# A change to a kernel

A Trainium2 kernel in raw Bass. Each change is traced through the code before it is run; then its result is given, and at the end why.

## The inputs

From the reference program:

~~~python
kernel_name = 'mk_xattn_ffn_d1_seqx_r4_0ca18f'
~~~

The reference program's inputs, by name, type and shape:

~~~text
x: float32 [16, 128, 1024]
ctx_4096: float32 [16, 128, 1024]
L0_xattn_Wq: float32 [512, 128]
L0_xattn_Wk: float32 [512, 128]
L0_xattn_Wv: float32 [512, 128]
L0_xattn_Wo: float32 [128, 512]
L0_xattn_bo: float32 [128]
L0_xattn_g: float32 [1, 128, 1]
L0_ffn_Wq: float32 [64, 1024]
L0_ffn_Wr: float32 [48, 64]
L0_ffn_aux_keys: float32 [256, 64]
L0_ffn_aux_values: float32 [256, 1024]
L0_ffn_Wvd: float32 [64, 1024]
L0_ffn_Wvu: float32 [1024, 64]
L0_ffn_Wu1: float32 [256, 1024]
L0_ffn_bu1: float32 [256]
L0_ffn_Wu2: float32 [1, 256]
L0_ffn_bu2: float32 [1]
L0_ffn_gate_w1: float32 []
L0_ffn_gate_bias: float32 []
L0_ffn_log_rel: float32 [256]
~~~

## The kernel

This version passes the check below. Parts that the changes do not touch are left out, as marked.

~~~python
import concourse.bass as bass
from concourse import mybir
from contextlib import ExitStack
F32 = mybir.dt.float32
F32R = mybir.dt.float32r
ALU = mybir.AluOpType
ACT = mybir.ActivationFunctionType
AX = mybir.AxisListType.X
P = 128
B = 16
C = 128
N = 1024
H, DH = 8, 64
HD = H * DH
T = HD // P
J = N // P
HALF = N // 2
PAIR = 2 * H
EARLY = 8
YB = 4
BY_VECTOR = (4, 8, 12, 13, 14, 15)
BLK = 32
QUAD = P // BLK
MOVED = 16 * QUAD * QUAD
LN_EPS = 1e-5
NORM_FLOOR = 1e-24
BOT, RDIM, NSLOT, TOPK, VB = 64, 48, 256, 8, 64
UH = N // 4
UQ = UH + BOT
FAR = 3.0e38
TAU_LOW, TAU_HIGH, EARLY_EXIT = 0.5, 2.0, 0.05
def wait(engine, sem, value):
    if value > 0:
        engine.wait_ge(sem, value)
def place(h):
    return (h % 2) * (H // 2) + h // 2
def attention_ffn_kernel(nc, x, ctx_rows, ctx_cols, WqT_raw, WkT_raw, Wv_rows, WoT_rows, bo_row, g_col, Wuq_cols,
# ... lines 38 to 40 left out
    with ctx:
        def sb(name, shape, dt=F32, scope=ctx):
            return scope.enter_context(nc.sbuf_tensor(name, shape, dt))
        def sem(name):
            return ctx.enter_context(nc.semaphore(name))
# ... lines 46 to 52 left out
        VV = sb("VV", [P, NSLOT // P, P])
        with ExitStack() as whole:
            scoreB = sb("scoreB", [P, 2 * NSLOT], scope=whole)
        score_lo = sb("score_lo", [P, 2 * NSLOT], F32R)
# ... lines 57 to 59 left out
        o_sb = sb("o_sb", [P, 2, J, C])
# ... lines 61 to 71 left out
        l2 = sb("l2", [P, J])
        rn = sb("rn", [P, J])
# ... lines 74 to 78 left out
        l2c = sb("l2c", [P, J])
# ... lines 80 to 87 left out
        kt = sb("kt", [P, T, N], scope=att)
# ... lines 89 to 91 left out
        ekT = sb("ekT", [P, T, QUAD, J * BLK], scope=att)
        ctxT = sb("ctxT", [P, 2, J, C], scope=att)
# ... lines 94 to 101 left out
        valuesT = stage2[:, 0:2 * N].rearrange("p (j s) -> p j s", j=J)
        WvdT = stage2[:, 2 * N:2 * N + HD].rearrange("p (j d) -> p j d", j=J)
        keysT = stage2[0:BOT, 2 * N + HD:2 * N + HD + NSLOT]
        WrT = stage2[0:BOT, 3 * N:3 * N + RDIM]
        Wr_in = stage2[0:RDIM, 3 * N + 64:3 * N + 64 + BOT]
        rkT = stage2[0:RDIM, 3 * N + 256:3 * N + 256 + NSLOT]
        ffn = ExitStack()
        Wuq_in = sb("Wuq_in", [P, J, UQ], scope=ffn)
        WuqT = [sb(f"WuqT{s}", [P, J, UQ], F32R, ffn) for s in ("_hi", "_lo")]
# ... lines 111 to 115 left out
        hT = [sb(f"hT{s}", [P, 2, J, C], F32R, ffn) for s in ("_hi", "_lo")]
        Wu2 = sb("Wu2", [P, UH], scope=ffn)
        units = sb("units", [P, 2, UH], scope=ffn)
        query_hi = sb("query_hi", [P, B, C], F32R, ffn)
# ... lines 120 to 134 left out
        replaced = sb("replaced", [P, NSLOT], scope=ffn)
        score_hi = sb("score_hi", [P, 2 * NSLOT], F32R, ffn)
        logits = sb("logits", [P, 2, NSLOT], scope=ffn)
        nlmax = sb("nlmax", [P, 2], scope=ffn)
        w_sb = sb("w_sb", [P, 2, NSLOT], scope=ffn)
# ... lines 140 to 142 left out
        wT = sb("wT", [P, 2, NSLOT // P, C], scope=ffn)
# ... lines 144 to 155 left out
        ob = ps("ob", [P, HALF])
# ... lines 157 to 159 left out
        def unit_psum(b):
            return gm if b < EARLY else turn[:, b % 2 * HALF:(b % 2 + 1) * HALF]
        def early_step(b, i):
            return 4 * (b - B - 1) + i
        small = [gm[:, :], ob[:, :]]
        w_psum = turn[:, 0:NSLOT]
# ... lines 166 to 168 left out
        def query_psum(b):
            return q_slot[:, b % 2 * HALF:b % 2 * HALF + P] if b >= B - 2 else small[b % 2][:, 0:P]
        def queries(b):
            if b == B:
                return range(B - 2, B)
            return range(2 * (b - EARLY - 1), 2 * (b - EARLY))
# ... lines 175 to 185 left out
        log_rel_in = sem("log_rel_in")
# ... lines 187 to 199 left out
        vv_prod = sem("vv_prod")
        vv_copied = sem("vv_copied")
        rk_prod = sem("rk_prod")
        rk_copied = sem("rk_copied")
        b1_prod = sem("b1_prod")
        score_ready = sem("score_ready")
# ... lines 206 to 214 left out
        ctx_hi_done = sem("ctx_hi_done")
        ctx_lo_done = sem("ctx_lo_done")
        k_prod = sem("k_prod")
        k_max = sem("k_max")
# ... lines 219 to 224 stand in the diff
        g_copied = sem("g_copied")
        m_prod = sem("m_prod")
        mt_copied = sem("mt_copied")
        mt_biased = sem("mt_biased")
# ... lines 229 to 263 left out
        hT_hi_done = sem("hT_hi_done")
        hT_lo_done = sem("hT_lo_done")
# ... lines 266 to 268 left out
        rows_T = sem("rows_T")
        query_hi_done = sem("query_hi_done")
        query_done = sem("query_done")
        score_split = sem("score_split")
# ... lines 273 to 295 left out
        y_ready = sem("y_ready")
        y_last = sem("y_last")
        block = ctx.enter_context(nc.Block())
        PERIODS = B + 3
# ... lines 300 to 305 stand in the diff
                wait(sp, ctx_hi_done, b)
                wait(sp, ctx_lo_done, b)
                sp.dma_start(ctx_in[:, :], ctx_rows[b]).then_inc(ctx_loaded, 16)
            def load_ctxT(b):
                wait(sp, g_prod, 2 * (b - 1))
                sp.dma_start(ctxT[:, b % 2, :, :], ctx_cols[b]).then_inc(ctxT_in[b % 2], 16)
            def load_x(b):
                sp.dma_start(X[:, b, :], x[b]).then_inc(x_in[b % 2], 16)
            def move_k(b, half):
# ... lines 315 to 321 stand in the diff
            sp.dma_start(WkT_in, WkT_raw).then_inc(k_weights_in, 16)
            load_ctx(0)
            load_x(0)
            sp.dma_start(WqT_in, WqT_raw).then_inc(q_weights_in, 16)
            sp.dma_start(Wv_in, Wv_rows).then_inc(head_weights_in, 16)
            sp.dma_start(WoT_in, WoT_rows).then_inc(head_weights_in, 16)
# ... lines 328 to 330 left out
            sp.dma_start(ident[:, :], identity).then_inc(ident_in, 16)
            sp.dma_start(bo_bc[:, :], bo_row.broadcast_to([P, C])).then_inc(side_in, 16)
            sp.dma_start(g_in[:, :], g_col).then_inc(side_in, 16)
            load_ctxT(1)
            for b in range(B):
                if 2 <= b + 1 < B:
                    load_x(b + 1)
                move_k(b, 0)
                if b >= 2:
                    load_ctxT(b)
                if 2 <= b + 2 < B:
# ... lines 342 to 348 stand in the diff
            sp.wait_ge(g_prod, 2 * B)
            sp.wait_ge(m_prod, B)
            for src, dst in ((Wu2_row.broadcast_to([P, UH]), Wu2[:, :]),
                             (bu2_row.broadcast_to([P, 1]), bu2[:, :]),
                             (gate_w_row.broadcast_to([P, 1]), gate_w[:, :]),
                             (gate_b_row.broadcast_to([P, 1]), gate_b[:, :])):
                sp.dma_start(dst, src).then_inc(ffn_in, 16)
            sp.dma_start(WvuT_in[:, :], WvuT_raw).then_inc(wvu_in, 16)
            for b in range(B):
                if b in BY_VECTOR:
                    for n, cols in enumerate(last_parts(b)):
                        sp.wait_ge(y_last, own(b) + n)
                        sp.dma_start(out[b][:, cols], y_out[:, b % YB, cols]).then_inc(out_stored[b % YB], 16)
                else:
                    sp.wait_ge(y_ready, own(b))
                    sp.dma_start(out[b], y_out[:, b % YB, :]).then_inc(out_stored[b % YB], 16)
            for k in range(YB):
                sp.wait_ge(out_stored[k], 16 * (B // YB + (k == YB - 1)))
        @block.tensor
        def _(pe):
# ... lines 369 to 372 left out
            def k_tile(b, i):
                pe.wait_ge(ctx_lo_done, b + 1)
                wait(pe, k_exp, 4 * b + i - (b == 0))
                for n in range(2):
                    cols = slice(n * HALF, (n + 1) * HALF)
                    last = product(k_psum(b, i)[:, cols], [w[:, i * P:(i + 1) * P] for w in WkT],
                                   [ctx_hi[:, b % 2, cols], ctx_lo[:, b % 2, cols]])
                last.then_inc(k_prod, 1)
            def q_pair(b, i):
                pe.wait_ge(x_split, b + 1)
                wait(pe, q_sub, 4 * b + i)
                for n in range(2):
                    rows = slice((2 * i + n) * P, (2 * i + n + 1) * P)
                    last = product(q_slot[:, n * HALF:(n + 1) * HALF],
                                   [xn_hi[:, b % 2, rows], xn_lo[:, b % 2, rows]], [w[:, :] for w in WqT])
                last.then_inc(q_prod, 1)
            def q_turn(b, i):
                pe.wait_ge(q_mul, 4 * b + i + 1)
                for t in range(T):
                    for n in range(2):
                        last = nc.tensor.transpose(turn[:, (2 * t + n) * P:(2 * t + n + 1) * P],
                                                   qs_sb[:, i % 2, n * HALF + t * P:n * HALF + (t + 1) * P],
                                                   ident[:, :])
# ... lines 396 to 402 stand in the diff
                cols = slice(half * 2 * P, (half + 1) * 2 * P)
                for j in js:
                    last = nc.tensor.matmul(gm[:, cols], ctxT[:, b % 2, j, :], ekT[:, 2 * half:2 * half + 2, :, j * BLK:(j + 1) * BLK],
                                            start=(j == 0), stop=(j == J - 1))
                if js[-1] == J - 1:
                    last.then_inc(g_prod, 1)
            def m_product(b):
                pe.wait_ge(g_copied, b + 1)
                for h in range(H):
                    r = DH * (h % 2)
                    last = nc.tensor.matmul(gm[r:r + DH, (h // 2) * C:(h // 2 + 1) * C],
                                            g_sb[:, h * DH:(h + 1) * DH], U[:, place(h), :], start=True, stop=True)
                last.then_inc(m_prod, 1)
            def o_pair(b, i):
                pe.wait_ge(q_copied, 4 * b + i + 1)
                if i == 0:
                    pe.wait_ge(mt_biased, b + 1)
                    if b == 0:
                        pe.wait_ge(score_ready, 2)
                if i % 2 == 0:
                    wait(pe, o_copied, 2 * b + i // 2)
                for j in (2 * i, 2 * i + 1):
                    for t in range(T):
                        last = nc.tensor.matmul(ob[:, (j % 4) * C:(j % 4 + 1) * C],
                                                q_hd[:, t, j * P:(j + 1) * P], mt_sb[:, b % 2, t, :],
                                                start=(t == 0), stop=(t == T - 1))
                last.then_inc(o_prod, 1)
            def o_turn(b):
                pe.wait_ge(o_scaled, b + 1)
                for j in range(J):
                    last = nc.tensor.transpose(turn[:, j * P:(j + 1) * P], o_sb[:, b % 2, j, :], ident[:, :])
                last.then_inc(o_T, 1)
            def head_products():
                pe.wait_ge(head_weights_in, 16 * 2)
                for h in range(H):
                    r = DH * (h % 2)
# ... lines 439 to 451 stand in the diff
                pe.wait_ge(rk_copied, 1)
                nc.tensor.matmul(ob[0:BOT, 0:NSLOT], Wr_in, rkT, start=True, stop=True).then_inc(b1_prod, 1)
            def h_transpose(b, k):
                pe.wait_ge(h_done, b + 1)
                wait(pe, hT_hi_done, b - 1)
                wait(pe, hT_lo_done, b - 1)
                for j in range(J):
                    last = nc.tensor.transpose(slot[k][:, j * P:(j + 1) * P], hbuf[:, k, j * P:(j + 1) * P],
                                               ident[:, :])
                last.then_inc(h_T, 1)
            def hidden_products(b, k):
                pe.wait_ge(hT_hi_done, b + 1)
                pe.wait_ge(hT_lo_done, b + 1)
                before = b if b < EARLY else b - 1
# ... lines 466 to 468 left out
                for j in range(J):
                    for n, (a, c) in enumerate(((0, 0), (1, 0), (0, 1))):
                        last = nc.tensor.matmul(dst[:, 0:UQ], hT[a][:, k, j, :], WuqT[c][:, j, :],
                                                start=(j == 0 and n == 0), stop=(j == J - 1 and n == 2))
                last.then_inc(units_prod, 1)
            def query_transpose(b, k):
                pe.wait_ge(rows_copied, max(b, EARLY - 1) + 1)
                wait(pe, query_done, b - 1)
                nc.tensor.transpose(query_psum(b), q_rows[:, b, :], ident[:, :]).then_inc(rows_T, 1)
# ... lines 478 to 486 stand in the diff
                        [score_hi[:, :], score_lo[:, :]]).then_inc(scores, 1)
            def hidden_step(b):
                if b == EARLY + 5:
                    pe.wait_ge(logsum_done, 1)
                    pe.wait_ge(query_done, 2 * (b - EARLY - 1))
# ... lines 492 to 496 left out
                if b < B:
                    if b == 0:
                        pe.wait_ge(mt_copied, B)
                        pe.wait_ge(wuq_hi, 1)
# ... lines 501 to 509 stand in the diff
                    if b == EARLY + 1:
                        pe.wait_ge(units_biased, EARLY)
                        pe.wait_ge(o_copied, 2 * B)
                        pe.wait_ge(query_ones, 1)
                    if b == EARLY + 5:
# ... lines 515 to 520 stand in the diff
                    for n in range(2, 4):
                        score(n)
            copies = {q_turn: (q_copied, 4), o_turn: (x1_done, 1)}
            used = []
# ... lines 525 to 528 left out
                used.append((user, copies[user][1] * b + i + 1))
            pe.wait_ge(k_weights, 2)
            for b in range(PERIODS):
                p, o, e = b - 1, b - 2, b - 3
# ... lines 533 to 538 stand in the diff
                            pe.wait_ge(u_done, 1)
                            pe.wait_ge(ident_in, 16)
                        take_turn(q_turn, qb, qi)
                        q_turn(qb, qi)
                    if has(p):
                        if p == 0 and i == 0:
# ... lines 545 to 559 stand in the diff
                    if has(e) and i == 2:
                        take_turn(o_turn, e)
                        o_turn(e)
                    if has(o):
                        o_pair(o, i)
# ... lines 565 to 572 stand in the diff
                        h_transpose(0, 0)
                    if early_step(b, i) >= 0:
                        hidden_step(early_step(b, i))
            for b in range(EARLY, B + 1):
                hidden_step(b)
            def w_transpose(b, k):
                pe.wait_ge(w_done, b + 1)
                wait(pe, wT_copied, b)
                for s in range(NSLOT // P):
                    last = nc.tensor.transpose(w_psum[:, s * C:(s + 1) * C], w_sb[:, k, s * P:(s + 1) * P],
                                               ident[:, :])
                last.then_inc(w_T, 1)
            def z_product(b, k):
                pe.wait_ge(wT_copied, b + 1)
                wait(pe, z_split, b)
                for s in range(NSLOT // P):
                    last = nc.tensor.matmul(z_psum, VV[:, s, :], wT[:, k, s, :], start=(s == 0),
                                            stop=(s == NSLOT // P - 1))
                last.then_inc(z_prod, 1)
            def f_product(b, k):
                pe.wait_ge(z_split, b + 1)
                if b == 0:
                    pe.wait_ge(logits_ready, 2)
                if b == 1:
                    pe.wait_ge(query_done, B)
                if b >= 2:
                    pe.wait_ge(y_last if b - 2 in BY_VECTOR else f_scaled, own(b - 2))
                for n in range(2):
                    cols = slice(n * HALF, (n + 1) * HALF)
                    nc.tensor.matmul(slot[k][:, cols], zT[:, k, :], WvuT_hi[:, cols], start=True, stop=False)
                    last = nc.tensor.matmul(slot[k][:, cols], zT[:, k, :], WvuT_lo[:, cols], start=False, stop=True)
                last.then_inc(f_prod, 1)
            pe.wait_ge(units_biased, B)
            pe.wait_ge(rows_copied, B)
            pe.wait_ge(wvu_hi, 1)
            pe.wait_ge(wvu_lo, 1)
# ... lines 609 to 620 stand in the diff
                act.wait_ge(ctx_loaded, 16 * (b + 1))
                wait(act, k_prod, 4 * (b - 1))
                nc.scalar.copy(ctx_hi[:, b % 2, :], ctx_in[:, :]).then_inc(ctx_hi_done, 1)
            def x_layernorm(b):
# ... lines 625 to 629 left out
            def x_high(b):
                act.wait_ge(x_norm, b + 1)
                wait(act, q_prod, 4 * (b - 1))
                nc.scalar.copy(xn_hi[:, b % 2, :], xn[:, :]).then_inc(x_hi, 1)
            def k_exponential(b, i):
                act.wait_ge(k_max, 4 * b + i + 1)
                wait(act, k_T, 4 * b + i - 1)
                wait(act, krec_done, b - 1)
                nc.scalar.activation(ek[:, i % 2, :], k_psum(b, i)[:, :], ACT.Exp, bias=nkm[:, i:i + 1],
                                     accum_out=ksum[:, b % 2, i:i + 1]).then_inc(k_exp, 1)
            def g_copy(b):
                act.wait_ge(g_prod, 2 * (b + 1))
                wait(act, m_prod, b)
                nc.scalar.copy(g_sb[:, :], gm[:, :]).then_inc(g_copied, 1)
# ... lines 644 to 646 left out
            def q_copy(b, i):
                act.wait_ge(q_T, 4 * b + i + 1)
                wait(act, o_prod, 4 * (b - 1) + i + 1)
                nc.scalar.copy(q_hd[:, :, 2 * i * P:2 * (i + 1) * P],
                               turn[:, :].rearrange("p (t n) -> p t n", t=T)).then_inc(q_copied, 1)
            def o_copy(b, half):
                act.wait_ge(o_prod, 4 * b + 2 * (half + 1))
                wait(act, o_T, b - 1)
                wait(act, l2_sum, 2 * b)
                nc.scalar.copy(o_sb[:, b % 2, 4 * half:4 * half + 4, :],
                               ob[:, :].rearrange("p (j c) -> p j c", c=C)).then_inc(o_copied, 1)
            def o_square(b, half):
                act.wait_ge(o_copied, 2 * b + half + 1)
                wait(act, rn_pow, b)
                wait(act, o_T, b)
                for j in range(4 * half, 4 * half + 4):
                    last = nc.scalar.activation(o_sb[:, (b + 1) % 2, j, :], o_sb[:, b % 2, j, :], ACT.Square,
                                                accum_out=l2[:, j:j + 1])
                last.then_inc(l2_sum, 1)
            def mt_scale(b):
# ... lines 667 to 669 left out
                for t in range(T):
                    last = nc.scalar.mul(mt_sb[:, b % 2, t, :], gm[:, t * C:(t + 1) * C], kscale[:, t:t + 1])
                last.then_inc(mt_copied, 1)
# ... lines 673 to 678 left out
            def hT_high(b, k):
                act.wait_ge(h_T, b + 1)
                wait(act, units_prod, b - 1)
                nc.scalar.copy(hT[0][:, k, :, :], slot[k][:, :].rearrange("p (j c) -> p j c", j=J)).then_inc(hT_hi_done, 1)
            def unit_gelu(b, k):
                act.wait_ge(units_biased, b + 1)
                nc.scalar.activation(units[:, k, :], units[:, k, :], ACT.Gelu_apprx_tanh).then_inc(gelu_done, 1)
            def unit_sum(b, k):
# ... lines 687 to 692 stand in the diff
                    act.wait_ge(m_prod, B)
                    hT_high(0, 0)
                if b + 1 < B:
                    hT_high(b + 1, (b + 1) % 2)
                if has(b - 1):
                    unit_gelu(b - 1, (b - 1) % 2)
                if b + 2 < B:
                    h_scale(b + 2, b % 2)
                if b == EARLY + 3:
                    act.wait_ge(varh_step, 2)
# ... lines 703 to 708 stand in the diff
                nc.scalar.copy(weights[0][:, :], raw).then_inc(done, 1)
# ... lines 710 to 716 stand in the diff
                    if i == 0 and has(o):
                        mt_scale(o)
                    if i == 0 and has(e):
                        o_copy(e, 1)
                    if i == 2 and has(o):
                        o_copy(o, 0)
# ... lines 723 to 731 stand in the diff
                        if qb == 0 and qi == 0:
                            act.wait_ge(k_weights, 2)
                            act.wait_ge(q_weights, 2)
                        q_copy(qb, qi)
                    if i == 0 and has(e):
                        o_square(e, 1)
                    if i == 3 and has(o):
                        o_square(o, 0)
# ... lines 740 to 764 stand in the diff
                    if b == B and i == 2:
                        act.wait_ge(wuq_in, 16)
# ... lines 767 to 773 stand in the diff
                        hidden_step(early_step(b, i))
            for b in range(EARLY, B + 1):
                hidden_step(b)
            def softmax_exp(b, k):
# ... lines 778 to 781 left out
            def wT_copy(b, k):
                act.wait_ge(w_T, b + 1)
                wait(act, z_prod, b - 1)
                nc.scalar.copy(wT[:, k, :, :].rearrange("p s c -> p (s c)"), w_psum).then_inc(wT_copied, 1)
            def zT_copy(b, k):
                act.wait_ge(z_prod, b + 1)
                wait(act, f_prod, b - 1)
                nc.scalar.copy(zT[:, k, :], z_psum).then_inc(z_copied, 1)
# ... lines 790 to 794 left out
            for i in range(1, B + 2):
                if has(i - 1):
# ... lines 797 to 803 left out
                if has(i - 4) and i - 4 not in BY_VECTOR:
                    f_scale(i - 4, i % 2)
                if has(i - 2):
                    zT_copy(i - 2, i % 2)
                if i == 2:
# ... lines 809 to 814 stand in the diff
        def _(pool):
            def ctx_low(b):
                pool.wait_ge(ctx_hi_done, b + 1)
                nc.gpsimd.tensor_tensor(ctx_lo[:, b % 2, :], ctx_in[:, :], ctx_hi[:, b % 2, :].bitcast(F32),
                                        ALU.subtract).then_inc(ctx_lo_done, 1)
# ... lines 820 to 826 left out
            def x_low(b):
                pool.wait_ge(x_hi, b + 1)
                nc.gpsimd.tensor_tensor(xn_lo[:, b % 2, :], xn[:, :], xn_hi[:, b % 2, :].bitcast(F32),
                                        ALU.subtract).then_inc(x_split, 1)
# ... lines 831 to 840 left out
            def norm_scale(b):
# ... lines 842 to 844 left out
                nc.gpsimd.tensor_tensor(rn[:, :], l2c[:, :], half_neg[:, 0:J], ALU.pow).then_inc(rn_pow, 1)
                pool.wait_ge(rn_pow, b + 1)
                nc.gpsimd.tensor_tensor(o_sb[:, b % 2, :, :], o_sb[:, b % 2, :, :],
                                        rn[:, :].unsqueeze(2).broadcast_to([P, J, C]), ALU.mult).then_inc(o_scaled, 1)
# ... lines 849 to 855 left out
                nc.gpsimd.tensor_tensor(X[:, b, :], X[:, b, :], hbuf[:, b % 2, :], ALU.add).then_inc(y_done, 1)
            nc.gpsimd.memset(half_neg[:, :], -0.5).then_inc(consts, 1)
            nc.gpsimd.memset(ones[:, :], 1.0).then_inc(consts, 1)
# ... lines 859 to 872 stand in the diff
                p, o, e = b - 1, b - 2, b - 3
                for i in range(4):
                    if i == 0 and has(o):
                        mt_bias(o)
                    qb, qi = (p, i - 1) if i else (o, 3)
                    if has(qb):
# ... lines 879 to 881 left out
                    if i == 0 and has(e - 1):
                        rstd2_pow(e - 1)
                    if i == 1 and b > 0 and has(b + 1):
                        ctx_low(b + 1)
                    if i == 1 and has(e):
                        norm_scale(e)
                    if i == 3 and 0 < b < B:
# ... lines 889 to 895 stand in the diff
            rstd2_pow(B - 1)
            def output_scale(b):
                pool.wait_ge(wrec_done, b // 2 + 1)
                pool.wait_ge(gate_done, 1)
                nc.gpsimd.tensor_tensor(oscale[:, b:b + 2, :], wrec[:, b:b + 2, :], gate[:, b:b + 2, :],
# ... lines 901 to 906 stand in the diff
                                            ALU.subtract).then_inc(wvu_lo, 1)
            output_scale(0)
            for b in range(B):
# ... lines 910 to 917 left out
        def _(dve):
            V = nc.vector
# ... lines 920 to 931 left out
                                       ALU.mult).then_inc(x_nb, 1)
            def k_maximum(b, i):
                dve.wait_ge(k_prod, 4 * b + i + 1)
# ... lines 935 to 941 stand in the diff
                V.reciprocal(krec[:, :], ksum[:, b % 2, :]).then_inc(krec_done, 1)
                dve.wait_ge(krec_done, b + 1)
                wait(dve, mt_copied, b)
                V.tensor_scalar_mul(kscale[:, :], krec[:, :], float(DH) ** -0.5).then_inc(kscale_done, 1)
            def q_shift(b, i):
# ... lines 947 to 953 left out
                V.tensor_tensor(qs_sb[:, i % 2, :].rearrange("p (m d) -> p m d", d=DH), q,
                                qm[:, :].unsqueeze(2).broadcast_to([P, PAIR, DH]), ALU.subtract).then_inc(q_sub, 1)
# ... lines 956 to 980 left out
            def hT_low(b, k):
                dve.wait_ge(hT_hi_done, b + 1)
                wait(dve, units_prod, b - 1)
                V.tensor_tensor(hT[1][:, k, :, :], slot[k][:, :].rearrange("p (j c) -> p j c", j=J),
                                hT[0][:, k, :, :].bitcast(F32), ALU.subtract).then_inc(hT_lo_done, 1)
            def unit_bias(b, k):
                dve.wait_ge(units_prod, b + 1)
                wait(dve, learned_done, b - 1)
# ... lines 989 to 1009 stand in the diff
            def log_mean():
                dve.wait_ge(logtotal, 1)
                V.tensor_scalar(logmean[:, :], logtotal_psum, 1.0 / (B * C), 1e-6, ALU.mult, ALU.add).then_inc(normv_step, 1)
# ... lines 1013 to 1035 left out
            def top_max(b):
                dve.wait_ge(scores, b + 1)
                V.max(top8[:, b % 2, :], score_psum(b)[:, 0:NSLOT]).then_inc(top_step, 1)
            def top_replace(b):
                dve.wait_ge(top_step, 2 * b + 1)
                wait(dve, masked, b)
                V.match_replace(replaced[:, :], top8[:, b % 2, :], score_psum(b)[:, 0:NSLOT], FAR).then_inc(top_step, 1)
            def top_logits(b):
                dve.wait_ge(top_step, 2 * b + 2)
                wait(dve, w_done, b - 1)
                V.scalar_tensor_tensor(logits[:, b % 2, :], replaced[:, :], FAR, score_psum(b)[:, NSLOT:2 * NSLOT],
                                       ALU.subtract, ALU.add).then_inc(masked, 1)
# ... lines 1048 to 1051 left out
            def weight_reciprocal(b):
                dve.wait_ge(w_done, b + 2)
                V.reciprocal(wrec[:, b:b + 2, :], wsum[:, b:b + 2, :]).then_inc(wrec_done, 1)
            def z_low(b, k):
                dve.wait_ge(z_copied, b + 1)
                V.tensor_tensor(zT[VB:P, k, :], z_psum[VB:P, :], zT[VB:P, k, :].bitcast(F32),
                                ALU.subtract).then_inc(z_split, 1)
# ... lines 1059 to 1063 left out
                for cols in last_parts(b):
                    V.scalar_tensor_tensor(y_out[:, b % YB, cols], slot[k][:, cols], oscale[:, b, :], X[:, b, cols],
                                           ALU.mult, ALU.add).then_inc(y_last, 1)
            def hidden_step(b):
# ... lines 1068 to 1100 stand in the diff
                    logit_max(2)
            def weights_low(weights, raw, done):
                dve.wait_ge(done, 1)
                V.tensor_tensor(weights[1][:, :], raw, weights[0][:, :].bitcast(F32), ALU.subtract).then_inc(done, 1)
            weights_low(WkT, WkT_in, k_weights)
            dve.wait_ge(ctx_hi_done, 1)
            V.tensor_tensor(ctx_lo[:, 0, :], ctx_in[:, :], ctx_hi[:, 0, :].bitcast(F32),
                            ALU.subtract).then_inc(ctx_lo_done, 1)
# ... lines 1109 to 1121 stand in the diff
                        q_reciprocal(qb, qi)
                    if i == 0 and 0 < b < B:
                        x_statistics(b)
                    if i == 1:
                        if has(p):
# ... lines 1127 to 1129 left out
                        if has(e - 1):
                            scale_bias(e - 1)
                    if has(p):
                        q_shift(p, i)
                    if i == 2 and has(e):
                        residual(e)
                    if i == 3 and has(e):
# ... lines 1137 to 1141 left out
                    if b == B and i == 3:
                        dve.wait_ge(wuq_hi, 1)
                        V.tensor_tensor(WuqT[1][:, :, :], Wuq_in[:, :, :], WuqT[0][:, :, :].bitcast(F32),
                                        ALU.subtract).then_inc(wuq_lo, 1)
# ... lines 1146 to 1148 left out
            for n, src in enumerate((bu2, gate_w, gate_b)):
                last = V.tensor_scalar_mul(half3[:, n:n + 1], src[:, :], 0.5)
            last.then_inc(half3_done, 1)
# ... lines 1152 to 1154 left out
            for b in range(EARLY, B + 1):
                if b == EARLY + 1:
                    dve.wait_ge(wvu_in, 16)
                    V.tensor_copy(WvuT_hi[:, :], WvuT_in[:, :]).then_inc(wvu_hi, 1)
                if b == EARLY + 4:
                    dve.wait_ge(logv_done, 1)
                    V.reduce_sum(logsum[:, :], logv[:, :], AX).then_inc(logsum_done, 1)
# ... lines 1162 to 1189 stand in the diff
INPUTS = ["x", "ctx_4096", "L0_xattn_Wq", "L0_xattn_Wk", "L0_xattn_Wv", "L0_xattn_Wo", "L0_xattn_bo", "L0_xattn_g",
          "L0_ffn_Wq", "L0_ffn_Wr", "L0_ffn_aux_keys", "L0_ffn_aux_values", "L0_ffn_Wvd", "L0_ffn_Wvu",
          "L0_ffn_Wu1", "L0_ffn_bu1", "L0_ffn_Wu2", "L0_ffn_bu2", "L0_ffn_gate_w1", "L0_ffn_gate_bias",
          "L0_ffn_log_rel"]
def layouts(a):
# ... lines 1195 to 1200 left out
    return {
        "x": a["x"],
        "ctx_rows": ctx,
        "ctx_cols": ctx.reshape(B, C, QUAD, J, BLK).transpose(0, 2, 4, 3, 1).reshape(B, P, J, C),
# ... lines 1205 to 1237 left out
~~~

## The check

Each version is built for the chip and then run in the instruction-level simulator with its race detector on. The run must end, and the outputs must be finite and agree with the reference within bounds. A version can fail by a data race, a semaphore race, a deadlock, NaN or inf, wrong values, a read of memory that it has not written, or a refusal by the build. The simulator fills memory that was never written with NaN and refuses most reads of bytes that still belong to an earlier tile.

## Change 1, to the kernel above

~~~diff
--- before.py
+++ after.py
@@ -219,6 +219,7 @@
         k_exp = sem("k_exp")
         k_T = sem("k_T")
         k_moved = [sem(f"k_moved{k}") for k in range(2)]
+        k_moved_first = [sem(f"k_moved_first{k}") for k in range(2)]
         krec_done = sem("krec_done")
         kscale_done = sem("kscale_done")
         g_prod = sem("g_prod")
@@ -300,6 +301,8 @@
         TABLES, FFN_DMAS = 5, 5
         def has(b):
             return 0 <= b < B
+        def moved(b):
+            return MOVED * b - MOVED // 2 if b else 0
         @block.sync
         def _(sp):
             def load_ctx(b):
@@ -315,7 +318,7 @@
                 sp.wait_ge(k_T, 4 * b + 2 * half + 2)
                 wait(sp, g_prod, 2 * (b - 1) + half + 1)
                 for q in range(QUAD):
-                    for a in range(QUAD):
+                    for a in range(QUAD // 2 if b == 0 else QUAD):
                         sp.dma_start(ekT[q * BLK:(q + 1) * BLK, 2 * half:2 * half + 2, a, :],
                                      kt[a * BLK:(a + 1) * BLK, 2 * half:2 * half + 2,
                                         q * J * BLK:(q + 1) * J * BLK]).then_inc(k_moved[half], 16)
@@ -342,7 +345,7 @@
                     load_ctx(b + 2)
                 move_k(b, 1)
             for half in range(2):
-                sp.wait_ge(k_moved[half], MOVED * B)
+                sp.wait_ge(k_moved[half], moved(B))
             sp.dma_start(Wuq_in[:, :, :], Wuq_cols).then_inc(wuq_in, 16)
             sp.dma_start(bu1[:, :], bu1_row.broadcast_to([P, UH])).then_inc(ffn_in, 16)
             sp.wait_ge(q_prod, 4 * B)
@@ -396,7 +399,9 @@
                 last.then_inc(q_T, 1)
             def g_part(b, half, js):
                 if js[0] == 0:
-                    pe.wait_ge(k_moved[half], MOVED * (b + 1))
+                    pe.wait_ge(k_moved[half], moved(b + 1))
+                    if b == 0:
+                        pe.wait_ge(k_moved_first[half], MOVED // 2)
                     if half == 0:
                         pe.wait_ge(ctxT_in[b % 2], 16 * (b // 2 + 1))
                         wait(pe, mt_copied, b)
@@ -439,13 +444,13 @@
                     last = nc.tensor.matmul(turn[:, place(h) * C:(place(h) + 1) * C], Wv_in[r:r + DH, h // 2, :],
                                             WoT_in[r:r + DH, h // 2, :], start=True, stop=True)
                 last.then_inc(u_prod, 1)
-            def value_products():
+            def value_products(s):
                 pe.wait_ge(table_in, 16 * TABLES)
-                for s in range(NSLOT // P):
-                    for j in range(J):
-                        last = nc.tensor.matmul(ob[:, s * VB:(s + 1) * VB], valuesT[:, j, s * P:(s + 1) * P],
-                                                WvdT[:, j, :], start=(j == 0), stop=(j == J - 1))
+                for j in range(J):
+                    last = nc.tensor.matmul(ob[:, s * VB:(s + 1) * VB], valuesT[:, j, s * P:(s + 1) * P],
+                                            WvdT[:, j, :], start=(j == 0), stop=(j == J - 1))
                 last.then_inc(vv_prod, 1)
+            def router_product():
                 nc.tensor.matmul(ob[0:RDIM, NSLOT:2 * NSLOT], WrT, keysT, start=True, stop=True).then_inc(rk_prod, 1)
             def score_product():
                 pe.wait_ge(vv_copied, 1)
@@ -478,9 +483,6 @@
             def score(b):
                 pe.wait_ge(query_done, b + 1)
                 pe.wait_ge(score_split, 2)
-                if b < 2:
-                    pe.wait_ge(hT_hi_done, B - 1)
-                    pe.wait_ge(hT_lo_done, B - 1)
                 if b >= 4:
                     pe.wait_ge(masked, b - 1)
                 product(score_psum(b), [query_hi[:, b, :], query_lo[:, b, :]],
@@ -501,9 +503,6 @@
                         pe.wait_ge(wuq_lo, 1)
                     if b == EARLY:
                         pe.wait_ge(x1_done, B)
-                    if b == B - 2:
-                        for n in range(2):
-                            score(n)
                     if b < B - 1:
                         hidden_products(b, b % 2)
                 if b > EARLY:
@@ -515,6 +514,9 @@
                         pe.wait_ge(normv_step, 1)
                     for n in queries(b):
                         query_transpose(n, n % 2)
+                if b == B - 2:
+                    for n in range(2):
+                        score(n)
                 if b == B - 1:
                     hidden_products(b, b % 2)
                     pe.wait_ge(query_done, B - 2)
@@ -533,6 +535,9 @@
                 for i in range(4):
                     if has(b):
                         k_tile(b, i)
+                    if b == 1 and i == 1:
+                        value_products(1)
+                        router_product()
                     qb, qi = (p, i - 2) if i >= 2 else (o, i + 2)
                     if has(qb):
                         if qb == 0 and qi == 0:
@@ -545,15 +550,13 @@
                             pe.wait_ge(q_weights, 2)
                             pe.wait_ge(k_exp, 4)
                         q_pair(p, i)
-                        if p == 0 and i == 1:
-                            g_part(p, 0, range(0, 8))
-                        if p == 0 and i == 3:
-                            g_part(p, 1, range(0, 8))
+                        if p == 0 and i == 0:
+                            value_products(0)
                         if p > 0 and i == 0:
                             g_part(p, 0, range(0, 4))
-                        if p > 0 and i == 1:
-                            g_part(p, 0, range(4, 8))
-                        if p > 0 and i == 2:
+                        if i == 1:
+                            g_part(p, 0, range(4 if p > 0 else 0, 8))
+                        if i == 2:
                             g_part(p, 1, range(0, 8))
                         if i == 3:
                             m_product(p)
@@ -565,8 +568,6 @@
                     if b == 0 and i == 3:
                         head_products()
                     if b == 1 and i == 2:
-                        value_products()
-                    if b == 1 and i == 3:
                         score_product()
                     if b == B and i == 3:
                         pe.wait_ge(k_exp, 4 * B)
@@ -609,12 +610,12 @@
             for i in range(1, B + 3):
                 if 4 <= i + 1 < B:
                     score(i + 1)
-                if has(i - 3):
-                    f_product(i - 3, (i - 3) % 2)
                 if has(i - 2):
                     z_product(i - 2, i % 2)
                 if has(i - 1):
                     w_transpose(i - 1, (i - 1) % 2)
+                if has(i - 3):
+                    f_product(i - 3, (i - 3) % 2)
         @block.scalar
         def _(act):
             def ctx_high(b):
@@ -687,6 +688,10 @@
                 act.wait_ge(gelu_weighted, b + 1)
                 nc.scalar.activation(units[:, k, :], units[:, k, :], ACT.Identity,
                                      accum_out=learned[:, b, :]).then_inc(learned_done, 1)
+            def query_high(b):
+                for n in b:
+                    act.wait_ge(rows_T, n + 1)
+                    nc.scalar.copy(query_hi[:, n, :], query_psum(n)).then_inc(query_hi_done, 1)
             def hidden_step(b):
                 if b == 0:
                     act.wait_ge(q_prod, 4 * B)
@@ -703,6 +708,12 @@
                     nc.scalar.activation(logv[:, :], varh[:, :], ACT.Ln, bias=ones[:, 0:1]).then_inc(logv_done, 1)
                 if 0 < b < B:
                     unit_sum(b - 1, (b - 1) % 2)
+                if b == EARLY + 2:
+                    act.wait_ge(score_ready, 2)
+                    act.wait_ge(log_rel_in, 16 * 2)
+                    nc.scalar.copy(score_hi[:, :], scoreB[:, :]).then_inc(score_split, 1)
+                if EARLY < b < B:
+                    query_high(queries(b))
             for weights, raw, come, done in ((WkT, WkT_in, k_weights_in, k_weights),
                                              (WqT, WqT_in, q_weights_in, q_weights)):
                 act.wait_ge(come, 16)
@@ -710,7 +721,12 @@
                 if weights is WkT:
                     ctx_high(0)
             x_layernorm(0)
+            k_exponential(0, 0)
+            ctx_high(1)
+            k_exponential(0, 1)
             x_high(0)
+            k_exponential(0, 2)
+            k_exponential(0, 3)
             for b in range(PERIODS):
                 p, o, e = b - 1, b - 2, b - 3
                 for i in range(4):
@@ -723,9 +739,9 @@
                     qb, qi = (p, i - 1) if i else (o, 3)
                     if has(qb):
                         q_exponential(qb, qi)
-                    if has(b):
+                    if 0 < b < B:
                         k_exponential(b, i)
-                    if i == 1 and has(b + 1):
+                    if i == 1 and 0 < b and has(b + 1):
                         ctx_high(b + 1)
                     qb, qi = (p, i - 2) if i >= 2 else (o, i + 2)
                     if has(qb):
@@ -740,25 +756,24 @@
                     if i == 1 and 0 < b < B:
                         x_layernorm(b)
                     if i == 2:
-                        if has(p) and p > 0:
+                        if has(p):
                             g_copy(p)
                         if 0 < b < B:
                             x_high(b)
                     if b == 1 and i == 0:
                         act.wait_ge(u_prod, 1)
                         nc.scalar.copy(U[:, :, :].rearrange("p h c -> p (h c)"), turn[:, :]).then_inc(u_done, 1)
-                    if b == 1 and i == 3:
-                        g_copy(0)
-                        act.wait_ge(vv_prod, 1)
+                    if b == 1 and i == 1:
+                        act.wait_ge(vv_prod, NSLOT // P)
+                        act.wait_ge(rk_prod, 1)
                         nc.scalar.copy(VV[:, :, :].rearrange("p s (r d) -> p s r d", d=VB),
                                        ob[:, 0:2 * VB].rearrange("p (s d) -> p s d", d=VB).unsqueeze(2).broadcast_to(
                                            [P, NSLOT // P, P // VB, VB])).then_inc(vv_copied, 1)
-                        act.wait_ge(rk_prod, 1)
                         nc.scalar.copy(rkT, ob[0:RDIM, NSLOT:2 * NSLOT]).then_inc(rk_copied, 1)
                         act.wait_ge(score_zeros, 1)
                         nc.scalar.mul(scoreB[0:BOT, NSLOT:2 * NSLOT], keysT,
                                       float(BOT) ** -0.5).then_inc(score_ready, 1)
-                    if b == 2 and i == 0:
+                    if b == 1 and i == 3:
                         act.wait_ge(b1_prod, 1)
                         nc.scalar.mul(scoreB[0:BOT, 0:NSLOT], ob[0:BOT, 0:NSLOT],
                                       float(RDIM) ** -0.5).then_inc(score_ready, 1)
@@ -767,7 +782,7 @@
                         nc.scalar.copy(WuqT[0][:, :, :], Wuq_in[:, :, :]).then_inc(wuq_hi, 1)
                     if b == B and i == 3:
                         for half in range(2):
-                            act.wait_ge(k_moved[half], MOVED * B)
+                            act.wait_ge(k_moved[half], moved(B))
                         h_scale(0, 0)
                         h_scale(1, 1)
                     if early_step(b, i) >= 0:
@@ -809,6 +824,7 @@
                     act.wait_ge(gate_arg, 1)
                     nc.scalar.activation(gb[:, :], ga[:, :], ACT.Tanh, bias=half3[:, 2:3],
                                          scale=half3[:, 1:2]).then_inc(gate_tanh, 1)
+                    query_high(queries(B))
                 if has(i - 1):
                     wT_copy(i - 1, (i - 1) % 2)
         @block.gpsimd
@@ -859,14 +875,23 @@
             pool.wait_ge(consts, 2)
             nc.gpsimd.memset(scoreB[BOT:P, :], 0.0).then_inc(score_zeros, 1)
             pool.wait_ge(score_zeros, 1)
+            def move_k(half):
+                pool.wait_ge(k_T, 2 * half + 2)
+                for q in range(QUAD):
+                    for a in range(QUAD // 2, QUAD):
+                        nc.gpsimd.dma_start(ekT[q * BLK:(q + 1) * BLK, 2 * half:2 * half + 2, a, :],
+                                            kt[a * BLK:(a + 1) * BLK, 2 * half:2 * half + 2,
+                                               q * J * BLK:(q + 1) * J * BLK]).then_inc(k_moved_first[half], 16)
             rstd_pow(0)
-            x_low(0)
-            ctx_low(1)
             nc.gpsimd.dma_start(valuesT, values_cols).then_inc(table_in, 16)
             nc.gpsimd.dma_start(WvdT, Wvd_cols).then_inc(table_in, 16)
             nc.gpsimd.dma_start(keysT, keysT_raw).then_inc(table_in, 16)
             nc.gpsimd.dma_start(WrT, WrT_raw).then_inc(table_in, 16)
             nc.gpsimd.dma_start(Wr_in, Wr_raw).then_inc(table_in, 16)
+            ctx_low(1)
+            x_low(0)
+            for half in range(2):
+                move_k(half)
             for n in range(2):
                 nc.gpsimd.dma_start(scoreB[BOT:BOT + 1, n * NSLOT:(n + 1) * NSLOT], log_rel_row).then_inc(log_rel_in, 16)
             for b in range(PERIODS):
@@ -889,7 +914,7 @@
                         x_low(b)
                     if b == B and i == 3:
                         for half in range(2):
-                            pool.wait_ge(k_moved[half], MOVED * B)
+                            pool.wait_ge(k_moved[half], moved(B))
                         nc.gpsimd.memset(q_rows[:, :, BOT:P], 1.0).then_inc(query_ones, 1)
                     if early_step(b, i) >= 0:
                         hidden_sum(early_step(b, i))
@@ -901,6 +926,10 @@
                                         ALU.mult).then_inc(oscale_done, 1)
             for b in range(EARLY, B):
                 hidden_sum(b)
+                if b == EARLY + 4:
+                    pool.wait_ge(score_split, 1)
+                    nc.gpsimd.tensor_tensor(score_lo[:, :], scoreB[:, :], score_hi[:, :].bitcast(F32),
+                                            ALU.subtract).then_inc(score_split, 1)
                 if b == EARLY + 2:
                     pool.wait_ge(wvu_hi, 1)
                     nc.gpsimd.tensor_tensor(WvuT_lo[:, :], WvuT_in[:, :], WvuT_hi[:, :].bitcast(F32),
@@ -935,7 +964,9 @@
                 V.tensor_reduce(nkm[:, i:i + 1], k_psum(b, i)[:, :], AX, ALU.max, negate=True).then_inc(k_max, 1)
             def k_turn(b, i):
                 dve.wait_ge(k_exp, 4 * b + i + 1)
-                wait(dve, k_moved[i // 2], MOVED * b)
+                wait(dve, k_moved[i // 2], moved(b))
+                if b == 1:
+                    dve.wait_ge(k_moved_first[i // 2], MOVED // 2)
                 V.transpose(kt[:, i, :], ek[:, i % 2, :]).then_inc(k_T, 1)
             def k_scale(b):
                 dve.wait_ge(k_exp, 4 * (b + 1))
@@ -989,21 +1020,11 @@
                 V.tensor_tensor(units[:, k, :], unit_psum(b)[:, 0:UH], bu1[:, :], ALU.add).then_inc(units_biased, 1)
             def query_rows(b):
                 V.tensor_copy(q_rows[:, b, 0:BOT], unit_psum(b)[:, UH:UQ]).then_inc(rows_copied, 1)
-            def query_split(b):
-                for n in b:
-                    dve.wait_ge(rows_T, n + 1)
-                    V.tensor_copy(query_hi[:, n, :], query_psum(n)).then_inc(query_hi_done, 1)
+            def query_low(b):
                 for n in b:
                     dve.wait_ge(query_hi_done, n + 1)
                     V.tensor_tensor(query_lo[:, n, :], query_psum(n), query_hi[:, n, :].bitcast(F32),
                                     ALU.subtract).then_inc(query_done, 1)
-            def score_halves():
-                dve.wait_ge(score_ready, 2)
-                dve.wait_ge(log_rel_in, 16 * 2)
-                V.tensor_copy(score_hi[:, :], scoreB[:, :]).then_inc(score_split, 1)
-                dve.wait_ge(score_split, 1)
-                V.tensor_tensor(score_lo[:, :], scoreB[:, :], score_hi[:, :].bitcast(F32),
-                                ALU.subtract).then_inc(score_split, 1)
             def unit_weights(b, k):
                 dve.wait_ge(gelu_done, b + 1)
                 V.tensor_tensor(units[:, k, :], units[:, k, :], Wu2[:, :], ALU.mult).then_inc(gelu_weighted, 1)
@@ -1068,33 +1089,31 @@
                 if b == 0:
                     dve.wait_ge(ffn_in, 16 * FFN_DMAS)
                     for half in range(2):
-                        dve.wait_ge(k_moved[half], MOVED * B)
+                        dve.wait_ge(k_moved[half], moved(B))
                     hT_low(0, 0)
                 if b + 1 < B:
                     hT_low(b + 1, (b + 1) % 2)
                 if b == B - 1:
-                    top_replace(1)
-                    query_split(queries(b))
-                    top_logits(1)
+                    top_max(0)
+                    top_replace(0)
+                    query_low(queries(b))
+                    top_max(1)
+                    top_logits(0)
+                if b == B:
+                    top_max(2)
                 if has(b - 1):
                     unit_weights(b - 1, (b - 1) % 2)
-                if b == B - 2:
-                    top_max(0)
-                    top_replace(0)
-                    top_max(1)
-                    top_logits(0)
+                if b == B - 1:
+                    top_replace(1)
                     logit_max(0)
-                if b == B - 1:
+                    top_logits(1)
                     logit_max(1)
                 if b < B:
                     unit_bias(b, b % 2)
                     query_rows(b)
                 if EARLY < b < B - 1:
-                    query_split(queries(b))
-                if b == EARLY + 2:
-                    score_halves()
+                    query_low(queries(b))
                 if b == B:
-                    top_max(2)
                     top_replace(2)
                     top_max(3)
                     top_logits(2)
@@ -1109,13 +1128,17 @@
             x_statistics(0)
             weights_low(WqT, WqT_in, q_weights)
             x_bias(0)
+            k_maximum(0, 0)
+            for i in range(1, 4):
+                k_maximum(0, i)
+                k_turn(0, i - 1)
             for b in range(PERIODS):
                 p, o, e = b - 1, b - 2, b - 3
                 for i in range(4):
                     kb, ki = (b, i - 1) if i else (p, 3)
-                    if has(kb):
+                    if has(kb) and b > 0:
                         k_turn(kb, ki)
-                    if has(b):
+                    if 0 < b < B:
                         k_maximum(b, i)
                     qb, qi = (p, i - 1) if i else (o, 3)
                     if has(qb):
@@ -1162,28 +1185,28 @@
                 if b == EARLY + 5:
                     log_mean()
                 hidden_step(b)
+            top_replace(3)
             gate_argument()
-            top_replace(3)
+            top_logits(3)
             z_low(0, 0)
-            top_logits(3)
             gate_value()
+            weight_reciprocal(0)
             logit_max(3)
-            weight_reciprocal(0)
-            query_split(queries(B))
+            query_low(queries(B))
             top_max(4)
             for i in range(4, B + 3):
                 if i < B:
                     top_replace(i)
+                if has(i - 3):
+                    z_low(i - 3, (i - 3) % 2)
                 if i + 1 < B:
                     top_max(i + 1)
                 if i < B:
                     top_logits(i)
-                if has(i - 3):
-                    z_low(i - 3, (i - 3) % 2)
+                if i % 2 == 0 and i <= B:
+                    weight_reciprocal(i - 2)
                 if i < B:
                     logit_max(i)
-                if i % 2 == 0 and i <= B:
-                    weight_reciprocal(i - 2)
                 if i - 4 in BY_VECTOR:
                     finish(i - 4, i % 2)
             finish(B - 1, (B - 1) % 2)
~~~

### Trace

**Step 1. Inventory, in diff order.**
- Semaphores: `k_moved_first[0..1]` are new. `moved(b)` replaces `MOVED * b`.
- SP `move_k`: for b = 0 only a = 0, 1 are moved. The closing wait uses `moved(B)`.
- PE `g_part`: waits on both semaphores for b = 0.
- PE `value_products(s)` and `router_product`: split (`ob` bank, `vv_prod`, `rk_prod`). `score` loses its hT waits, and scores 0 and 1 move behind the queries of step B-2. In period 1 the value, router, `g_part` and `score_product` calls are re-placed. In the tail `f_product` goes last.
- ACT: `query_high` (`query_hi`, `query_hi_done`) and the `score_hi` copy arrive. Four `k_exponential(0, i)` and `ctx_high(1)` go to the prologue. `g_copy(0)`, VV, rkT and scoreB move earlier. `query_high(queries(B))` is added in the tail.
- Pool: own `move_k` for a = 2, 3; the `ctx_low`/`x_low` order changes; `score_lo` subtract added.
- DVE: `k_turn` waits; `query_split` becomes `query_low`; `score_halves` removed; steps B-1 and B reordered; prologue maxima and turns; tail reordered.

**Step 2. Move counts.** MOVED = 16·4·4 = 256. SP issues 4·2 DMAs of 16 for b = 0, giving 128; `moved(1)` = 256 - 128 = 128. Pool gives `k_moved_first[half]` 4·2·16 = 128 = `MOVED // 2`. `moved(2)` = 384 = 128 + 256, and `moved(16)` = 3968 = 128 + 15·256. Can period-1 DMAs fill a period-0 wait? `move_k(1, 0)` waits `k_T` 6, so `k_turn(1, 1)` has run, and that one waited for both semaphores. The counts do not mix.

**Step 3. ekT.** Pool writes a = 2, 3 of half 0 after `k_T` 2 and half 1 after `k_T` 4. `g_part(0, half)` waits for both counts. SP's overwrite for b = 1 follows `k_T` 6 or 8, behind `k_moved_first`. Ordered.

**Step 4. Prologue progress.** DVE runs max 0, max 1, turn 0, max 2, turn 1, max 3, turn 2, then in period 1 turn 3. `k_exponential(0, 2)` wants `k_T` 1 and `(0, 3)` wants 2; both are supplied. `k_tile(0, 3)` wants `k_exp` 2. Pool's `ctx_low(1)` wants `ctx_hi_done` 2 and `x_low(0)` wants `x_hi` 1, both from the ACT prologue. Pool's `move_k(1)` wants `k_T` 4, from DVE period 1, i = 0, and nothing printed before that turn needs Pool's loop. This advances.

**Step 5. ob in period 1.** `value_products(0)`, then `(1)`, then the router are closed groups on separate columns. By the Trainium skill's PSUM page a later first matmul clears bits, not data, so the finished sums stay. ACT waits `vv_prod` 2 and `rk_prod` 1. `score_product` waits `vv_copied` and `rk_copied` before reusing `ob`. `o_pair(0, 0)` still waits `score_ready` 2.

**Step 6. Score halves.** ACT at step 10 waits `score_ready` 2 and `log_rel_in` 32, then raises `score_split` to 1. Pool at b = 12 waits for 1 and raises it to 2. Both operands are SBUF, so Pool may take them. `score(0)` waits for 2. The bank layout of `score_psum` is left out; the removed hT waits of 15 are nevertheless covered, because `hidden_products(14)` now stands in front and waits `hT_hi_done` 15 and `hT_lo_done` 15.

**Step 7. Query split across engines, middle trip b = 10.** ACT order: hT_high(11), unit_gelu(9), h_scale(12), score_hi, with `unit_sum(9)` before that copy, then `query_high(2, 3)`. `unit_sum(9)` waits `gelu_weighted` 10. DVE order: hT_low(11), `unit_weights(9)` giving 10, unit_bias(10), query_rows(10), `query_low(2, 3)`, which waits `query_hi_done` 3 and 4. The weights come before the low halves on DVE, so ACT gets past `unit_sum`. No cycle at steps 9 to 14.

**Step 8. Last trip, b = 15 = B-1.** DVE takes the other branch, in this order:
- `top_max(0)`, waiting `scores` 1, supplied by PE step 14;
- `top_replace(0)`;
- `query_low(queries(b))`, where `queries(15)` = range(12, 14);
- `top_max(1)`, `top_logits(0)`;
- `if has(b - 1): unit_weights(b - 1, ...)`, that is `unit_weights(14)`.

`query_low` opens with `dve.wait_ge(query_hi_done, n + 1)`, so 13. Steps 9 to 14 on ACT have handled queries 0 to 11, so the count stands at 12. Who gives the thirteenth? Only `query_high`, in ACT step 15.

**Step 9. ACT step 15.** No hT_high; `unit_gelu(14)` wants `units_biased` 15, supplied by DVE step 14. Next comes `if 0 < b < B: unit_sum(b - 1, ...)`, so `unit_sum(14)`, whose first line is `act.wait_ge(gelu_weighted, b + 1)`, which is 15. Only then comes `query_high(queries(15))`. `gelu_weighted` is raised only in `unit_weights`: calls for 0 to 13 give 14. The fifteenth is `unit_weights(14)`, which on DVE stands behind `query_low(12, 13)`.

Can another engine break this? No printed line raises `query_hi_done` outside ACT or `gelu_weighted` outside DVE. The Trainium skill's PSUM page calls the ScalarE and VectorE queues strict FIFO, so neither can pass its blocked wait. DVE waits for ACT, and ACT for DVE: a cycle of two. The former `query_split` did both halves on DVE and needed nothing from ACT here.

**Step 10. Remaining places.** `top_step` counts: max 0, replace 0, max 1, replace 1 give 1 to 4, and max 2, replace 2, max 3 give 5 to 7; each replace finds 2b+1 and each logits 2b+2. `top8[0]` is rewritten by max 2 only after `top_logits(0)` waited for 2. In the tail PE's `f_product` follows `w_transpose`; `f_product(0)` keeps its `logits_ready` wait. Part of the ACT tail is left out, but it lies behind the block at step 15.

**Step 11. Weighing.** The early regrouping of moves, values and scores shows no fault in the printed lines. The cycle at step 15 holds on every schedule, since both orders are program order and both thresholds are exact. PE also stalls at `pe.wait_ge(query_done, B - 2)`, since 14 is never reached. The forecast is a hang before the first output is stored.

Verdict before the run: it deadlocks (chance of passing: 3 in 100).

### Result

The version deadlocked.

~~~text
DeadlockException: Deadlock detected!
simulate(): machine quiescent with 20 timeline(s) still parked — deadlock:
  core 0 I-4389: parked on SemWait { wait: SyncWait { sync_type: semaphore, id: 199, ant_name: Some("query_done"), wait_mode: sem_ge_imm, wait_value: Some(14), wait_reg: None }, receive_overhead_ns: 12 }
  core 0 I-6136: parked on SemWait { wait: SyncWait { sync_type: semaphore, id: 202, ant_name: Some("gelu_weighted"), wait_mode: sem_ge_imm, wait_value: Some(15), wait_reg: None }, receive_overhead_ns: 8 }
  core 0 I-6892: parked on SemWait { wait: SyncWait { sync_type: semaphore, id: 222, ant_name: Some("wrec_done"), wait_mode: sem_ge_imm, wait_value: Some(1), wait_reg: None }, receive_overhead_ns: 8 }
  core 0 I-722: parked on SemWait { wait: SyncWait { sync_type: semaphore, id: 224, ant_name: Some("y_ready"), wait_mode: sem_ge_imm, wait_value: Some(1), wait_reg: None }, receive_overhead_ns: 0 }
  core 0 I-8633: parked on SemWait { wait: SyncWait { sync_type: semaphore, id: 198, ant_name: Some("query_hi_done"), wait_mode: sem_ge_imm, wait_value: Some(13), wait_reg: None }, receive_overhead_ns: 7 }
[cut]
~~~

## Trying a fix

Steps 8 and 9 found this cycle: VectorE parks on `query_hi_done` 13 in `query_low`, ScalarE on `gelu_weighted` 15 in `unit_sum(14)`. TensorE's `query_done` 14 follows from it. `unit_weights(14)` can be put before `query_low` on VectorE, as steps 9 to 14 already have that order.

~~~diff
--- before.py
+++ after.py
@@ -1094,4 +1094,6 @@
                 if b + 1 < B:
                     hT_low(b + 1, (b + 1) % 2)
+                if has(b - 1):
+                    unit_weights(b - 1, (b - 1) % 2)
                 if b == B - 1:
                     top_max(0)
@@ -1102,6 +1104,4 @@
                 if b == B:
                     top_max(2)
-                if has(b - 1):
-                    unit_weights(b - 1, (b - 1) % 2)
                 if b == B - 1:
                     top_replace(1)
~~~

`unit_weights(14)` needs only `gelu_done` 15, which ScalarE gives from `units_biased` 15, so `gelu_weighted` reaches 15 and `query_high` can raise `query_hi_done` to 14. At step 16 `unit_weights(15)` likewise needs only `units_biased` 16 from step 15. No count or space changes. The remaining risk is a fault in the rearranged tail, never reached so far and partly left out; its printed waits show no cycle. Chance of passing: 80 in 100.

The patched version passed the check.

The pass confirms that the cycle is gone in the simulator and that no second fault showed in the rearranged tail; the patched version was not run on a chip. The patch cures the fault. It also orders more: `top_max(0)` and `top_replace(0)`, and at `b == B` `top_max(2)`, now stand behind the `gelu_done` wait of `unit_weights`. By the printed waits, ScalarE's `query_high` before `unit_sum` in step 15 is another place to mend.

## Why change 1 failed

The deciding rule, that a blocked wait holds all later work of its engine, comes from code order plus the PSUM page's "strict FIFO" for ScalarE and VectorE. A chip would hang as well (not run). The original was protected because `query_split` did both halves on DVE.

The trace in hindsight. Steps 8 and 9 decided it, with the exact thresholds of the message; step 11's stall of PE is there too. Recounted: 8 DMAs of 16 give 128, `moved(16)` = 3968, and twelve queries are done before step 15. Step 6 left the `score_psum` banks open, and step 10 the omitted ACT tail. The deadlock comes before that tail and settles nothing there; the pass of the patched version shows both clean in the simulator only. Steps 2 to 5 are likewise backed by that pass, since the patch leaves those lines alone.

To carry over. When half of a job moves to another engine, compare both program orders at each step, special last-step branches included: here the new cross-engine wait closed a cycle with the older `gelu_weighted` wait only at `b == B - 1`.
